# A change to a kernel

A Trainium2 kernel in raw Bass. Each change is traced through the code before it is run; then its result is given, and at the end why.

## The inputs

From the reference program:

~~~python
kernel_name = 'mk_adaln_d1_jaxref_r8_78a280'
~~~

The reference program's inputs, by name, type and shape:

~~~text
L0_attn_x: float32 [16, 256, 128]
L0_attn_time_decay: float32 [1, 1, 128]
L0_attn_time_first: float32 [1, 1, 128]
L0_attn_time_mix_k: float32 [1, 1, 128]
L0_attn_time_mix_v: float32 [1, 1, 128]
L0_attn_time_mix_r: float32 [1, 1, 128]
L0_attn_Wk: float32 [128, 128]
L0_attn_Wv: float32 [128, 128]
L0_attn_Wr: float32 [128, 128]
L0_attn_Wo: float32 [128, 128]
L0_ffn_gate_w: float32 [8, 128]
L0_ffn_w1: float32 [8, 512, 128]
L0_ffn_w2: float32 [8, 128, 512]
L0_ffn_w3: float32 [8, 512, 128]
L0_c: float32 [16, 128]
L0_wmod: float32 [128, 768]
~~~

## The kernel

This version passes the check below. Parts that the changes do not touch are left out, as marked.

~~~python
from contextlib import ExitStack
import concourse.bass as bass
from concourse import mybir
F32 = mybir.dt.float32
BF16 = mybir.dt.bfloat16
I32 = mybir.dt.int32
U32 = mybir.dt.uint32
ALU = mybir.AluOpType
ACT = mybir.ActivationFunctionType
AX_X = mybir.AxisListType.X
P = 128
B, T, C = 16, 256, 128
TOKENS = B * T
E, F = 8, 512
FB = F // P
CHUNK = 512
SEQS = CHUNK // T
TILES = CHUNK // P
NCH = TOKENS // CHUNK
PAIRT = 2 * TILES
REGION = TOKENS + P
DUMMY = E * REGION
# ... lines 23 to 29 stand in the diff
EPS = 1e-5
JITTER2 = 0.02
assert (2 * TOKENS + E * (P - 1)) // P <= NT and NT % RING == 0
def bc(ap, axis, n):
    u = ap.unsqueeze(axis)
    shape = list(u.shape)
    shape[axis] = n
    return u.to_broadcast(shape)
def block_program(nc, x_d, par_d, wproj_d, gatew_d, w1_d, w3_d, w2_d, cT_d, wmod_d, out_d):
    with ExitStack() as ctx:
        def sb(name, shape, dt=F32):
            return ctx.enter_context(nc.sbuf_tensor(name, shape, dt))
        sems = {}
        def S(name):
            if name not in sems:
                sems[name] = ctx.enter_context(nc.semaphore(name))
            return sems[name]
        rows_d = nc.dram_tensor("expert_rows", [DUMMY + P, ROW], F32, kind="Internal").ap()
        y_d = nc.dram_tensor("choice_rows", [2 * TOKENS, C], F32, kind="Internal").ap()
        gates_d = nc.dram_tensor("gate_scratch", [B, 2 * C], F32, kind="Internal").ap()
        bank = [ctx.enter_context(nc.psum_tensor(f"bank{i}", [P, 512], F32)) for i in range(8)]
# ... lines 51 to 58 stand in the diff
        ones8 = sb("ones8", [P, E])
        eps = sb("eps", [P, 1])
        par = sb("par", [P, 5])
        wproj = sb("wproj", [P, 4, C])
        wnow = sb("wnow", [P, 3, C])
        wprev = sb("wprev", [P, 3, C])
# ... lines 65 to 72 left out
        wmod = sb("wmod", [P, 6 * C])
        mods = sb("mods", [P, 4, B])
        gsign = sb("gsign", [B, 2 * C])
        gabs = sb("gabs", [B, 2 * C])
        graw = sb("graw", [B, 2 * C])
        gone = sb("gone", [B, 2 * C])
        gfix = sb("gfix", [B, 2 * C])
        gates = sb("gates", [P, B, 2, C])
# ... lines 81 to 86 stand in the diff
        thr = sb("thr", [P, TOKENS // P])
        pcol = sb("pcol", [P, 2])
        ids = sb("ids", [P, 2, TOKENS // P], I32)
        padrow = sb("padrow", [P, ROW])
        xs = sb("xs", [P, TOKENS // P, C])
        bn1 = sb("bn1", [P, TILES, 6])
# ... lines 93 to 109 stand in the diff
        sa_ = sb("state_a", [P, CHUNK + 1])
        sb_ = sb("state_b", [P, CHUNK + 1])
        num0 = sb("num0", [P, CHUNK])
        num = sb("num", [P, CHUNK])
        den0 = sb("den0", [P, CHUNK])
        den1 = sb("den1", [P, CHUNK])
        den = sb("den", [P, CHUNK])
        rabs = sb("rabs", [P, CHUNK])
        rexp = sb("rexp", [P, CHUNK])
        lden = sb("lden", [P, CHUNK])
# ... lines 120 to 126 stand in the diff
        pick = sb("pick", [P, 2, PAIRT, E])
        pbest = sb("pbest", [P, 2, PAIRT])
        hot = sb("hot", [P, 2, PAIRT, E])
        hots = sb("hots", [P, PAIRT, E], BF16)
        dif = sb("dif", [P, 2, PAIRT, E])
        mag = sb("mag", [P, 2, PAIRT, E])
        lim = sb("lim", [P, 2, PAIRT, E])
        keep = sb("keep", [P, 2, PAIRT, E])
        dexp = sb("dexp", [P, 2, PAIRT, E])
        kexp = sb("kexp", [P, 2, PAIRT, E])
        ksum = sb("ksum", [P, 2, PAIRT])
        base = sb("base", [P, E])
        pos = sb("pos", [P, PAIRT, E])
        hpos = sb("hpos", [P, 2, PAIRT, E])
        slot = sb("slot", [P, 2, PAIRT], I32)
# ... lines 142 to 146 left out
        padidx = sb("padidx", [P, E], I32)
# ... lines 148 to 155 left out
        table = sb("table", [1, 2, NT], I32)
        X = [sb(f"X{i}", [P, ROW]) for i in range(RING)]
        xT = [sb(f"xT{i}", [P, P]) for i in range(2)]
        sg = [sb(f"sg{i}", [P, F]) for i in range(2)]
        hh = [sb(f"hh{i}", [P, F]) for i in range(2)]
# ... lines 161 to 181 stand in the diff
            cut = 2 * TILES
            sp.dma_start(xs[:, 0:cut, :], xv[:, 0:cut, :]).then_inc(S("x_head"), 16)
            sp.dma_start(cT[:], cT_d).then_inc(S("cond_loaded"), 16)
            sp.dma_start(wmod[:], wmod_d).then_inc(S("cond_loaded"), 16)
            sp.dma_start(par[:], par_d).then_inc(S("par_loaded"), 16)
            sp.dma_start(wproj[:], wproj_d).then_inc(S("par_loaded"), 16)
            sp.dma_start(xs[:, cut:, :], xv[:, cut:, :]).then_inc(S("x_rest"), 16)
            sp.dma_start(gatew[:], gatew_d).then_inc(S("gatew_loaded"), 16)
            sp.wait_ge(S("gfix_ready"), 1)
            sp.dma_start(gates_d, gfix[:]).then_inc(S("gates_stored"), 16)
            sp.wait_ge(S("gates_stored"), 16)
            sp.dma_start(gates[:].rearrange("p b g c -> p (b g c)"),
                         gates_d.rearrange("b g -> (b g)").partition_broadcast(P)).then_inc(S("gates_loaded"), 16)
            sp.wait_ge(S("padrow_ready"), 2)
            sp.dma_start(rows_d[DUMMY:DUMMY + P, :], padrow[:]).then_inc(S("dummy_stored"), 16)
            sp.dma_start(w1[:], w1_d).then_inc(S("experts_loaded"), 16)
            sp.dma_start(w3[:], w3_d).then_inc(S("experts_loaded"), 16)
# ... lines 199 to 206 stand in the diff
                sp.dma_start(X[b][:], rows_d[bass.ds(row, P), :]).then_inc(S(f"tile_loaded{b}"), 16)
            for b in range(RING):
                load_tile(b, b)
            with sp.Fori(1, NT // RING, 1) as i:
                for b in range(RING):
                    sp.wait_ge(S(f"y_landed{b}"), i * 16)
                    load_tile(i * RING + b, b)
            for b in range(RING):
                sp.wait_ge(S(f"y_landed{b}"), 16 * NT // RING)
            yv = y_d.rearrange("(g k p) c -> p g k c", g=2, p=P)
            for c in range(NCH):
                for g in range(2):
                    sp.dma_start(ych[g][:, c * TILES:(c + 1) * TILES, :],
                                 yv[:, g, c * TILES:(c + 1) * TILES, :]).then_inc(S(f"y_loaded{c}"), 16)
            ov = out_d.rearrange("b (h p) c -> p (b h) c", p=P)
            for c in range(NCH):
                sp.wait_ge(S("out_ready"), c + 1)
                sp.dma_start(ov[:, c * TILES:(c + 1) * TILES, :],
                             xs[:, c * TILES:(c + 1) * TILES, :]).then_inc(S("out_stored"), 16)
            sp.wait_ge(S("out_stored"), 16 * NCH)
        @block.gpsimd
        def _(pool):
            pool.memset(ident[:], 0.0).then_inc(S("blank"), 1)
            pool.memset(before[:], 1.0).then_inc(S("blank"), 1)
            pool.memset(ones[:], 1.0).then_inc(S("ones_ready"), 1)
# ... lines 232 to 234 left out
            pool.affine_select(out=before[:], in_=before[:], compare_op=ALU.is_gt, fill=0.0, base=0,
                               pattern=[[1, P]], channel_multiplier=-1).then_inc(S("before_ready"), 1)
            fl = dict(allow_small_or_imprecise_dtypes=True)
            pool.iota(prio[:], [[-1, E]], base=E, channel_multiplier=0, **fl).then_inc(S("tables"), 1)
# ... lines 239 to 244 left out
            pool.iota(ids[:], [[TOKENS, 2], [P, TOKENS // P]], base=0, channel_multiplier=1).then_inc(S("ids_ready"), 1)
            pool.memset(padrow[:], 0.0).then_inc(S("padrow_ready"), 1)
            pool.wait_ge(S("padrow_ready"), 1)
            pool.iota(padrow[:, C:C + 1].bitcast(I32), [[0, 1]], base=NOWHERE, channel_multiplier=0)\
# ... lines 249 to 251 left out
            pool.tensor_tensor(wog[:], bc(wproj[:, 3, :], 1, B), gates[:, :, 0, :], ALU.mult)\
                .then_inc(S("wog_ready"), 1)
# ... lines 254 to 282 stand in the diff
                    rows_d, bass.IndirectOffsetOnAxis(ap=padidx[:, e:e + 1].bitcast(U32), axis=0),
                    padrow[:], None).then_inc(S("pads_landed"), 16)
            with pool.Fori(0, NT // RING, 1) as i:
                for b in range(RING):
                    pool.wait_ge(S("y_ready"), i * RING + (b + 1))
                    settle(pool)
                    pool.indirect_dma_start(
                        y_d, bass.IndirectOffsetOnAxis(ap=X[b][:, C:C + 1].bitcast(U32), axis=0), yy[b][:], None,
                        bounds_check=2 * TOKENS - 1, oob_is_err=False).then_inc(S(f"y_landed{b}"), 16)
        @block.tensor
        def _(pe):
            pe.wait_ge(S("cond_loaded"), 32)
            pe.wait_ge(S("csilu_ready"), 1)
            for n, j in enumerate((0, 1, 3, 4)):
                pe.matmul(pAttn[:, n * B:(n + 1) * B], wmod[:, j * C:(j + 1) * C], csilu[:], start=True, stop=True)
            for n, j in enumerate((2, 5)):
                m = pe.matmul(pBack[0:B, n * C:(n + 1) * C], csilu[:], wmod[:, j * C:(j + 1) * C],
# ... lines 300 to 302 left out
            def turn1(c, first=False):
                pe.wait_ge(S("xn_ready"), c + 1)
                if not first:
                    pe.wait_ge(S("hT_ready"), c)
                for k in range(TILES):
                    m = pe.transpose(pXn[:, k * P:(k + 1) * P], xn[:, k, :], ident[:])
                m.then_inc(S("xnT_ready"), 1)
            def project(c, n, dst, done):
                pe.matmul(seq2(dst[:]), wnow[:, n, :], hT[:, :, 1:], start=True, stop=False)
                pe.matmul(seq2(dst[:]), wprev[:, n, :], hT[:, :, 0:T], start=False, stop=True).then_inc(S(done), 1)
            def proj_k(c, first=False):
                pe.wait_ge(S("hT_ready"), c + 1)
                if not first:
                    pe.wait_ge(S("z_ready"), c)
                project(c, 0, pK, "k_ready")
            def proj_v(c, first=False):
                if not first:
                    pe.wait_ge(S("vprods_ready"), c)
                project(c, 1, pV, "v_ready")
            def proj_r(c, first=False):
# ... lines 323 to 371 stand in the diff
            proj_v(0, first=True)
            proj_r(0, first=True)
            pe.wait_ge(S("gatew_loaded"), 16)
# ... lines 375 to 387 stand in the diff
            m.then_inc(S("planT_ready"), 1)
            pe.wait_ge(S("table_ready"), 1)
            pe.wait_ge(S("experts_loaded"), 48)
            def turn_x(j, b, u, first=False):
# ... lines 392 to 394 left out
                pe.transpose(pXt[:, 0:P], X[b][:, 0:C], ident[:]).then_inc(S("tile_turned"), 1)
            def gate_up(j, b, first=False):
                off = pe.value_load(table[0:1, 1, bass.ds(j, 1)], min_val=0, max_val=(E - 1) * F)
# ... lines 398 to 400 left out
                pe.matmul(pGate[b % 2][:], xT[b % 2][:], w1[:, bass.ds(off, F)], start=True, stop=True)\
                    .then_inc(S("gate_ready"), 1)
                pe.matmul(pUp[b % 2][:], xT[b % 2][:], w3[:, bass.ds(off, F)], start=True, stop=True)\
# ... lines 404 to 422 left out
            def tile_step(s, b):
                flat = isinstance(s, int)
# ... lines 425 to 441 left out
        def _(act):
            act.preload_act_table_set("natural_log_exp_and_others")
            act.wait_ge(S("cond_loaded"), 32)
            act.activation(cexp[:], cT[:], ACT.Exp, scale=-1.0).then_inc(S("cexp_ready"), 1)
            act.wait_ge(S("par_loaded"), 32)
            act.activation(edecay[:], par[:, 0:1], ACT.Exp).then_inc(S("edecay_ready"), 1)
            act.wait_ge(S("eps_ready"), 1)
            def inv_std(c, mv, lnv, rstd, moments, logged, ready):
                act.wait_ge(S(moments), c + 1)
                act.activation(lnv[:], mv[:, :, 1], ACT.Ln, bias=eps[:, 0:1]).then_inc(S(logged), 1)
                act.wait_ge(S(logged), c + 1)
                act.activation(rstd[:], lnv[:], ACT.Exp, scale=-0.5).then_inc(S(ready), 1)
            def std1(c):
# ... lines 455 to 460 stand in the diff
                    act.wait_ge(S("r_ready"), c)
                for s in range(SEQS):
                    m = act.activation(hT[:, s, 1:], pXn[:, s * T:(s + 1) * T], ACT.Identity,
                                       scale=mods[:, 1, bass.ds(c * SEQS + s, 1)],
                                       bias=mods[:, 0, bass.ds(c * SEQS + s, 1)])
                m.then_inc(S("hT_ready"), 1)
            def modulate2(c):
                act.wait_ge(S("xn2T_ready"), c + 1)
                for s in range(SEQS):
                    m = act.activation(h2T[:, s * T:(s + 1) * T], pXn2[:, s * T:(s + 1) * T], ACT.Identity,
# ... lines 471 to 525 stand in the diff
                if not first:
                    act.wait_ge(S("up_ready"), j - 1)
                act.activation(xT[b % 2][:], pXt[:, 0:P], ACT.Copy).then_inc(S("xT_ready"), 1)
# ... lines 529 to 533 left out
            def weigh(j, b):
                act.wait_ge(S("down_ready"), j + 1)
                act.activation(yy[b][:], pY[:, 0:C], ACT.Copy, scale=X[b][:, C + 1:C + 2]).then_inc(S("y_ready"), 1)
            def tile_step(s, b):
                flat = isinstance(s, int)
                if not flat or s < NT:
                    silu(s, b, first=flat and s < 2)
                if not flat or s + 1 < NT:
                    take_x(s + 1, (b + 1) % RING, first=flat and s < 1)
                if not flat or s >= 2:
# ... lines 544 to 553 left out
        def _(dve):
# ... lines 555 to 559 left out
            dve.memset(ones8[:], 1.0).then_inc(S("edges_ready"), 1)
# ... lines 561 to 563 left out
            dve.reciprocal(cinv[:], cinv[:]).then_inc(S("cond"), 1)
            dve.wait_ge(S("cond"), 2)
            dve.tensor_tensor(csilu[:], cT[:], cinv[:], ALU.mult).then_inc(S("csilu_ready"), 1)
            def stats(c, bn, mv, told, ready):
                for k in range(TILES):
                    m = dve.bn_stats(bn[:, k, :], xs[:, bass.ds(c * TILES + k, 1), :])
                m.then_inc(S(told), 1)
                dve.wait_ge(S(told), c + 1)
                settle(dve)
                for k in range(TILES):
                    m = dve.bn_aggr(mv[:, k, :], bn[:, k, :])
                m.then_inc(S(ready), 1)
            def stats1(c):
# ... lines 577 to 598 stand in the diff
                m = dve.tensor_scalar_add(mods[:, m_, :], mp[:, m_, :], one)
            m.then_inc(S("mods_fixed"), 1)
            gp = pBack[0:B, 0:2 * C]
            dve.tensor_scalar(gsign[:], gp, 0.0, 2.0, ALU.is_ge, ALU.mult).then_inc(S("gate_parts"), 1)
            dve.tensor_copy(graw[:], gp).then_inc(S("gate_parts"), 1)
            dve.wait_ge(S("gate_parts"), 2)
            dve.scalar_tensor_tensor(gabs[:], graw[:], -1.0, graw[:], ALU.mult, ALU.max).then_inc(S("gate_parts"), 1)
            dve.tensor_scalar_add(gone[:], gsign[:], -1.0).then_inc(S("gate_parts"), 1)
            dve.wait_ge(S("gate_parts"), 4)
            dve.scalar_tensor_tensor(gfix[:], gabs[:], 0.25, gone[:], ALU.max, ALU.mult).then_inc(S("gfix_ready"), 1)
            dve.wait_ge(S("par_loaded"), 32)
            for n in range(3):
# ... lines 611 to 621 stand in the diff
                for s in range(SEQS):
                    m = dve.tensor_tensor_scan(pmax[:, s, 1:], wdecay[:, 0:1].to_broadcast([P, T]),
                                               pK[:, s * T:(s + 1) * T], NEG, ALU.add, ALU.max)
# ... lines 625 to 642 stand in the diff
                dve.wait_ge(S("a_ready"), c + 1)
                dve.tensor_tensor(num0[:], e1, sa_[:, 0:CHUNK], ALU.mult).then_inc(S("num0_ready"), 1)
                dve.wait_ge(S("den0_ready"), c + 1)
                dve.tensor_tensor(den1[:], den0[:], e2, ALU.add).then_inc(S("den1_ready"), 1)
                dve.wait_ge(S("num0_ready"), c + 1)
                dve.wait_ge(S("vprods_ready"), c + 1)
                dve.tensor_tensor(num[:], num0[:], ev[:], ALU.add).then_inc(S("num_ready"), 1)
                dve.wait_ge(S("den1_ready"), c + 1)
# ... lines 651 to 702 stand in the diff
                    dve.tensor_tensor(xc, xc, til(pAttn[:]), ALU.add).then_inc(S("x1_ready"), 1)
# ... lines 704 to 741 stand in the diff
                m.then_inc(S("plan_step"), 1)
                dve.wait_ge(S("plan_step"), made[0])
            dve.tensor_scalar(padidx[:], base[:], pcol[:, 0:1], None, ALU.add).then_inc(S("pads_ready"), 1)
            link(dve.tensor_tensor(cnt[:], base[:], ereg[:], ALU.subtract))
            link(dve.tensor_tensor(more[:], bc(cnt[:], 2, TOKENS // P), bc(thr[:], 1, E), ALU.is_gt))
            link(dve.tensor_reduce(ntile[:], more[:], AX_X, ALU.add))
            link(dve.tensor_tensor_scan(tend[:], ones8[:], ntile[:], 0.0, ALU.mult, ALU.add))
            link(dve.tensor_tensor(tstart[:], tend[:], ntile[:], ALU.subtract))
            link(dve.tensor_scalar(started[:], tstart[:], pcol[:, 0:1], None, ALU.is_le))
            link(dve.tensor_scalar(ended[:], tend[:], pcol[:, 0:1], None, ALU.is_le))
            link(dve.tensor_tensor(inside[:], started[:], ended[:], ALU.subtract))
            link(dve.scalar_tensor_tensor(rbase[:], tstart[:], -float(P), ereg[:], ALU.mult, ALU.add))
            link(dve.tensor_scalar(rowv[:], rbase[:], pcol[:, 1:2], None, ALU.add))
            link(dve.tensor_tensor(prod[:, 0, :], inside[:], rowv[:], ALU.mult))
            link(dve.tensor_tensor(prod[:, 1, :], inside[:], eoff[:], ALU.mult))
            link(dve.tensor_reduce(sums[:], prod[:], AX_X, ALU.add))
            dve.tensor_copy(plan[:, 1:2], sums[:, 1:2])
            dve.scalar_tensor_tensor(plan[:, 0:1], ended[:, E - 1:E], float(DUMMY), sums[:, 0:1],
                                     ALU.mult, ALU.add).then_inc(S("plan_ready"), 1)
# ... lines 761 to 763 left out
            def hidden(j, b, first=False):
# ... lines 765 to 768 left out
                dve.tensor_tensor(hh[b % 2][:], sg[b % 2][:], pUp[b % 2][:], ALU.mult).then_inc(S("h_ready"), 1)
# ... lines 770 to 778 left out
            with dve.Fori(0, NT // RING - 1, 1) as i:
                for u in range(RING):
                    hidden(i * RING + (RING + u), u)
                    take_h(i * RING + (RING + u - 1), (u + RING - 1) % RING)
# ... lines 783 to 798 stand in the diff
    import numpy as np
    import concourse.bacc as bacc
    from concourse.bass_utils import run_bass_kernel_spmd
    a = np.asarray
    arrays = {
        "x": a(L0_attn_x),
        "par": np.stack([a(v).reshape(-1) for v in (L0_attn_time_decay, L0_attn_time_first, L0_attn_time_mix_k,
# ... lines 806 to 810 left out
        "w2": a(L0_ffn_w2).reshape(E, C, FB, P).transpose(3, 0, 2, 1).reshape(P, E * F),
# ... lines 812 to 822 left out
~~~

## The check

Each version is built for the chip and then run in the instruction-level simulator with its race detector on. The run must end, and the outputs must be finite and agree with the reference within bounds. A version can fail by a data race, a semaphore race, a deadlock, NaN or inf, wrong values, a read of memory that it has not written, or a refusal by the build. The simulator fills memory that was never written with NaN and refuses most reads of bytes that still belong to an earlier tile.

## Change 1, to the kernel above

~~~diff
--- before.py
+++ after.py
@@ -23,7 +23,7 @@
 ROW = C + 2
 NT = 72
 RING = 8
-PAIR_DMAS = 16 * 2 * TILES
+PAIR_DMAS = 16 * 2 * PAIRT
 NEG = -1e38
 DROP = -3e38
 NOWHERE = 1 << 20
@@ -51,8 +51,8 @@
         pK, pV, pR, pXn, pXn2, pBack, pAttn, pSmall = bank
         pGate, pUp, pHt, pXt, pY = bank[0:2], bank[2:4], bank[4:6], bank[6], bank[7]
         pLogit = pSmall[:, 0:TILES * E]
-        pRank = pSmall[:, 64:64 + PAIRT * E]
-        pCount = pSmall[:, 192:192 + E]
+        pRank = pAttn[:, 0:PAIRT * E]
+        pCount = pAttn[:, 128:128 + E]
         ident = sb("ident", [P, P])
         before = sb("before", [P, P], BF16)
         ones = sb("ones", [P, P], BF16)
@@ -81,6 +81,7 @@
         wog = sb("wog", [P, B, C])
         edecay = sb("edecay", [P, 1])
         wdecay = sb("wdecay", [P, 1])
+        first_neg = sb("first_neg", [P, 1])
         prio = sb("prio", [P, E])
         ereg = sb("ereg", [P, E])
         eoff = sb("eoff", [P, E])
@@ -93,17 +94,18 @@
         mv1 = sb("mv1", [P, TILES, 2])
         lnv1 = sb("lnv1", [P, TILES])
         rstd1 = sb("rstd1", [P, TILES])
+        shift1 = sb("shift1", [P, TILES])
         bn2 = sb("bn2", [P, TILES, 6])
         mv2 = sb("mv2", [P, TILES, 2])
         lnv2 = sb("lnv2", [P, TILES])
         rstd2 = sb("rstd2", [P, TILES])
+        shift2 = sb("shift2", [P, TILES])
         xn = sb("xn", [P, TILES, C])
         xn2 = sb("xn2", [P, TILES, C])
         hT = sb("hT", [P, SEQS, T + 1])
         h2T = sb("h2T", [P, CHUNK])
         pmax = sb("pmax", [P, SEQS, T + 1])
         z = sb("z", [P, CHUNK])
-        arg = sb("arg", [P, 4, CHUNK])
         fac = sb("fac", [P, 4, CHUNK])
         fv = sb("fv", [P, CHUNK])
         ev = sb("ev", [P, CHUNK])
@@ -120,7 +122,7 @@
         garg = sb("garg", [P, CHUNK])
         gfac = sb("gfac", [P, CHUNK])
         yT = sb("yT", [P, CHUNK])
-        hrow = sb("hrow", [P, 2, 2, TILES, ROW])
+        hrow = sb("hrow", [P, 2, 2, 2, TILES, ROW])
         LL = sb("LL", [P, 2, PAIRT, E])
         top = sb("top", [P, 2, PAIRT])
         eq = sb("eq", [P, 2, PAIRT, E])
@@ -161,21 +163,27 @@
         hhT = [sb(f"hhT{i}", [P, F]) for i in range(2)]
         yy = [sb(f"yy{i}", [P, C]) for i in range(RING)]
         ych = [w[:].rearrange("p (k c) -> p k c", c=C) for w in (w1, w3)]
-        fsum = sb("fsum", [P, 2, TILES, C])
-        fgat = sb("fgat", [P, 2, TILES, C])
-        f1, e1, f2, e2 = (fac[:, i, :] for i in range(4))
+        f1, f2, e1, e2 = (fac[:, i, :] for i in range(4))
         seq2 = lambda ap: ap.rearrange("p (s t) -> p s t", s=SEQS)
         til = lambda ap: ap.rearrange("p (k c) -> p k c", k=TILES)
         def settle(eng):
             eng.sem_inc(S(f"settled_{eng.engine.name}"), 1)
         block = ctx.enter_context(nc.Block())
-        def front(eng, step):
-            step(0, 0)
-            with eng.Fori(0, (NCH - 2) // 2, 1) as i:
-                step(i * 2 + 1, 1)
-                step(i * 2 + 2, 0)
-            step(NCH - 1, 1)
-            step(NCH, 0)
+        def front(step):
+            step.loop = 0
+            for c in range(2):
+                step(c)
+            with step.engine.Fori(0, (NCH - 4) // 2, 1) as i:
+                step.loop = i
+                step(i * 2 + 2)
+                step(i * 2 + 3, odd=True)
+            for c in range(NCH - 2, NCH + 1):
+                step(c, odd=c == NCH - 1)
+        def step_kind(c):
+            flat = isinstance(c, int)
+            return flat and c == 0, not flat or c < NCH - 1, not flat or c < NCH - 2, not flat or c < NCH
+        def pair_of(c, loop, odd):
+            return (c - 3) // 2 if isinstance(c, int) else loop
         @block.sync
         def _(sp):
             xv = x_d.rearrange("b (h p) c -> p (b h) c", p=P)
@@ -199,8 +207,7 @@
             sp.dma_start(w2[:], w2_d).then_inc(S("experts_loaded"), 16)
             sp.wait_ge(S("dummy_stored"), 16)
             sp.wait_ge(S("pads_landed"), 16 * E)
-            sp.wait_ge(S("rows_landed0"), PAIR_DMAS * NCH // 2)
-            sp.wait_ge(S("rows_landed1"), PAIR_DMAS * NCH // 2)
+            sp.wait_ge(S("rows_landed"), PAIR_DMAS * NCH // 2)
             sp.wait_ge(S("table_ready"), 1)
             def load_tile(j, b):
                 row = sp.value_load(table[0:1, 0, bass.ds(j, 1)], min_val=0, max_val=DUMMY)
@@ -254,29 +261,26 @@
             pool.wait_ge(S("ids_ready"), 1)
             def address(q):
                 for h in range(2):
-                    pool.tensor_copy(hrow[:, h, :, :, C].bitcast(I32),
-                                     ids[:, :, bass.ds(q * PAIRT + h * TILES, TILES)]).then_inc(S(f"dest_ready{h}"), 1)
-            def scatter(q):
-                for h in range(2):
-                    pool.wait_ge(S(f"dest_ready{h}"), q + 1)
+                    m = pool.tensor_copy(hrow[:, q % 2, h, :, :, C].bitcast(I32),
+                                         ids[:, :, q * PAIRT + h * TILES:q * PAIRT + (h + 1) * TILES])
+                m.then_inc(S("dest_ready"), 1)
+            address(0)
+            address(1)
+            for q in range(NCH // 2):
                 pool.wait_ge(S("slots_ready"), q + 1)
                 pool.wait_ge(S("rows_ready"), q * 2 + 2)
-                settle(pool)
+                if q == 0:
+                    pool.wait_ge(S("dest_ready"), 2)
                 for h in range(2):
                     for k in range(TILES):
                         for g in range(2):
                             t = h * TILES + k
                             pool.indirect_dma_start(
                                 rows_d, bass.IndirectOffsetOnAxis(ap=slot[:, g, t:t + 1].bitcast(U32), axis=0),
-                                hrow[:, h, g, k, :], None).then_inc(S(f"rows_landed{h}"), 16)
-            address(0)
-            with pool.Fori(0, NCH // 2 - 1, 1) as q:
-                scatter(q)
-                for h in range(2):
-                    pool.wait_ge(S(f"rows_landed{h}"), q * PAIR_DMAS + PAIR_DMAS)
-                settle(pool)
-                address(q + 1)
-            scatter(NCH // 2 - 1)
+                                hrow[:, q % 2, h, g, k, :], None).then_inc(S("rows_landed"), 16)
+                if q + 2 < NCH // 2:
+                    pool.wait_ge(S("rows_landed"), PAIR_DMAS * (q + 1))
+                    address(q + 2)
             pool.wait_ge(S("pads_ready"), 1)
             for e in range(E):
                 pool.indirect_dma_start(
@@ -323,49 +327,51 @@
                 if not first:
                     pe.wait_ge(S("garg_ready"), c)
                 project(c, 2, pR, "r_ready")
-            def step(c, parity):
-                is0 = isinstance(c, int) and c == 0
-                last = isinstance(c, int) and c >= NCH - 1
-                ends = isinstance(c, int) and c == NCH
-                if not last:
+            def ranks(q):
+                pe.wait_ge(S("hots_ready"), q + 1)
+                hv = hots[:].rearrange("p t e -> p (t e)")
+                pe.matmul(pRank, before[:], hv, start=True, stop=False)
+                for d in range(1, PAIRT):
+                    m = pe.matmul(pRank[:, d * E:], ones[:], hv[:, 0:(PAIRT - d) * E],
+                                  start=False, stop=d == PAIRT - 1)
+                for t in range(PAIRT):
+                    m = pe.matmul(pCount, ones[:], hots[:, t, :], start=t == 0, stop=t == PAIRT - 1)
+                m.then_inc(S("ranks_ready"), 1)
+            def step(c, odd=False):
+                is0, has1, has2, has = step_kind(c)
+                if has1:
                     turn1(c + 1)
+                    proj_k(c + 1)
                 if not is0:
                     pe.wait_ge(S("xn2_ready"), c)
                     for k in range(TILES):
                         m = pe.transpose(pXn2[:, k * P:(k + 1) * P], xn2[:, k, :], ident[:])
                     m.then_inc(S("xn2T_ready"), 1)
-                if not last:
-                    proj_k(c + 1)
+                if odd:
+                    ranks(pair_of(c, step.loop, odd))
+                if has1:
+                    proj_v(c + 1)
                 if not is0:
                     pe.wait_ge(S("h2T_ready"), c)
                     for k in range(TILES):
                         m = pe.matmul(pLogit[:, k * E:(k + 1) * E], h2T[:, k * P:(k + 1) * P], gatew[:],
                                       start=True, stop=True)
                     m.then_inc(S("logits_ready"), 1)
+                    if not (isinstance(c, int) and c == 1):
+                        pe.wait_ge(S("rows_ready"), c - 1)
                     for k in range(TILES):
                         m = pe.transpose(pBack[:, k * P:(k + 1) * P], h2T[:, k * P:(k + 1) * P], ident[:])
                     m.then_inc(S("back_ready"), 1)
-                if not last:
-                    proj_v(c + 1)
+                if has1:
                     proj_r(c + 1)
-                if not ends:
+                if has:
                     pe.wait_ge(S("yT_ready"), c + 1)
                     for k in range(TILES):
                         m = pe.matmul(pAttn[:, k * P:(k + 1) * P], yT[:, k * P:(k + 1) * P],
                                       wog[:, bass.ds(c * SEQS + k // (TILES // SEQS), 1), :],
                                       start=True, stop=True)
                     m.then_inc(S("attn_ready"), 1)
-                if parity == 0 and not is0:
-                    q1 = c // 2 if isinstance(c, int) else step.pairs + 1
-                    pe.wait_ge(S("hots_ready"), q1)
-                    hv = hots[:].rearrange("p t e -> p (t e)")
-                    pe.matmul(pRank, before[:], hv, start=True, stop=False)
-                    for d in range(1, PAIRT):
-                        m = pe.matmul(pRank[:, d * E:], ones[:], hv[:, 0:(PAIRT - d) * E],
-                                      start=False, stop=d == PAIRT - 1)
-                    for t in range(PAIRT):
-                        m = pe.matmul(pCount, ones[:], hots[:, t, :], start=t == 0, stop=t == PAIRT - 1)
-                    m.then_inc(S("ranks_ready"), 1)
+            step.engine = pe
             pe.wait_ge(S("proj_ready"), 1)
             turn1(0, first=True)
             proj_k(0, first=True)
@@ -375,13 +381,8 @@
             pe.wait_ge(S("wog_ready"), 1)
             pe.wait_ge(S("before_ready"), 1)
             pe.wait_ge(S("ones_ready"), 1)
-            step(0, 0)
-            with pe.Fori(0, (NCH - 2) // 2, 1) as i:
-                step.pairs = i
-                step(i * 2 + 1, 1)
-                step(i * 2 + 2, 0)
-            step(NCH - 1, 1)
-            step(NCH, 0)
+            front(step)
+            ranks(NCH // 2 - 1)
             pe.wait_ge(S("plan_ready"), 1)
             for n in range(2):
                 m = pe.transpose(pSmall[0:1, 256 + n * NT:256 + (n + 1) * NT], plan[0:NT, n:n + 1], ident[0:NT, 0:NT])
@@ -455,6 +456,27 @@
                 inv_std(c, mv1, lnv1, rstd1, "moments1_ready", "lnv1_ready", "rstd1_ready")
             def std2(c):
                 inv_std(c, mv2, lnv2, rstd2, "moments2_ready", "lnv2_ready", "rstd2_ready")
+            def norm(c, dst, rstd, shift, ready):
+                for k in range(TILES):
+                    m = act.activation(dst[:, k, :], xs[:, bass.ds(c * TILES + k, 1), :], ACT.Identity,
+                                       scale=rstd[:, k:k + 1], bias=shift[:, k:k + 1])
+                m.then_inc(S(ready), 1)
+            def norm1(c):
+                act.wait_ge(S("shift1_ready"), c + 1)
+                norm(c, xn, rstd1, shift1, "xn_ready")
+            def norm2(c):
+                act.wait_ge(S("shift2_ready"), c + 1)
+                norm(c, xn2, rstd2, shift2, "xn2_ready")
+            def decay_factors(c, pos, z_ready):
+                plus, minus = ((edecay[:, 0:1], wdecay[:, 0:1]), (par[:, 1:2], first_neg[:, 0:1]))[pos]
+                if pos == 0:
+                    act.wait_ge(S("z_ready"), c + 1)
+                act.activation(fac[:, 2 * pos, :], z[:], ACT.Relu, bias=plus)
+                act.activation(fac[:, 2 * pos + 1, :], z[:], ACT.Relu, scale=-1.0, bias=minus)\
+                    .then_inc(S("args_ready"), 1)
+                act.wait_ge(S("args_ready"), c * 2 + (pos + 1))
+                act.activation(fac[:, 2 * pos:2 * pos + 2, :], fac[:, 2 * pos:2 * pos + 2, :], ACT.Exp, scale=-1.0)\
+                    .then_inc(S("facs_ready"), 1)
             def modulate1(c, first=False):
                 act.wait_ge(S("xnT_ready"), c + 1)
                 if not first:
@@ -471,55 +493,59 @@
                                        scale=mods[:, 3, bass.ds(c * SEQS + s, 1)],
                                        bias=mods[:, 2, bass.ds(c * SEQS + s, 1)])
                 m.then_inc(S("h2T_ready"), 1)
-            def step(c, parity):
-                is0 = isinstance(c, int) and c == 0
-                last = isinstance(c, int) and c >= NCH - 1
-                ends = isinstance(c, int) and c == NCH
-                if not last:
-                    std1(c + 1)
+            def step(c, odd=False):
+                is0, has1, has2, has = step_kind(c)
+                if has1:
+                    norm1(c + 1)
+                if has:
+                    decay_factors(c, 0, "z_ready")
                 if not is0:
                     std2(c - 1)
-                if not ends:
-                    act.wait_ge(S("args_ready"), c * 2 + 1)
-                    act.activation(fac[:, 0:2, :], arg[:, 0:2, :], ACT.Exp, scale=-1.0).then_inc(S("facs_ready"), 1)
-                    act.wait_ge(S("args_ready"), c * 2 + 2)
-                    act.activation(fac[:, 2:4, :], arg[:, 2:4, :], ACT.Exp).then_inc(S("facs_ready"), 1)
+                if has:
+                    decay_factors(c, 1, "z_ready")
+                if not is0:
+                    norm2(c - 1)
+                if has1:
+                    modulate1(c + 1)
+                if has:
                     act.wait_ge(S("r_ready"), c + 1)
                     act.activation(rabs[:], pR[:], ACT.Abs).then_inc(S("rabs_ready"), 1)
                     act.wait_ge(S("rabs_ready"), c + 1)
                     act.activation(rexp[:], rabs[:], ACT.Exp, scale=-1.0).then_inc(S("rexp_ready"), 1)
-                if not last:
-                    modulate1(c + 1)
                 if not is0:
                     modulate2(c - 1)
-                if not ends:
+                if odd:
+                    likely(pair_of(c, step.loop, odd))
+                if has:
                     act.wait_ge(S("den_ready"), c + 1)
                     act.activation(lden[:], den[:], ACT.Ln).then_inc(S("lden_ready"), 1)
-                if not is0:
-                    act.wait_ge(S("back_ready"), c)
-                    half = (parity + 1) % 2
-                    sent = (c - 1) // 2 if isinstance(c, int) else step.pairs
-                    act.wait_ge(S(f"dest_ready{half}"), sent + 1)
-                    for g in range(2):
-                        m = act.activation(hrow[:, half, g, :, 0:C], til(pBack[:]), ACT.Copy)
-                    m.then_inc(S("rows_ready"), 1)
-                if not ends:
                     act.wait_ge(S("garg_ready"), c + 1)
                     act.activation(gfac[:], garg[:], ACT.Exp).then_inc(S("gfac_ready"), 1)
-                if parity == 0 and not is0:
-                    q1 = c // 2 if isinstance(c, int) else step.pairs + 1
-                    act.wait_ge(S("dif_ready"), q1)
-                    act.activation(dexp[:], dif[:], ACT.Exp).then_inc(S("dexp_ready"), 1)
+                if has2:
+                    std1(c + 2)
+                if not is0:
+                    flat = isinstance(c, int)
+                    pair = (c - 1) // 2 if flat else step.loop + int(odd)
+                    half = (c - 1) % 2 if flat else int(not odd)
+                    parity = pair % 2 if flat else step.loop * -1 + 1 if odd else step.loop
+                    act.wait_ge(S("back_ready"), c)
+                    act.wait_ge(S("dest_ready"), pair + 1)
+                    for g in range(2):
+                        m = act.activation(hrow[:, bass.ds(parity, 1), half, g, :, 0:C].squeeze(1), til(pBack[:]),
+                                           ACT.Copy)
+                    m.then_inc(S("rows_ready"), 1)
+            def likely(q):
+                act.wait_ge(S("dif_ready"), q + 1)
+                act.activation(dexp[:], dif[:], ACT.Exp).then_inc(S("dexp_ready"), 1)
+            step.engine = act
             std1(0)
+            norm1(0)
             act.wait_ge(S("mods_fixed"), 1)
             modulate1(0, first=True)
-            step(0, 0)
-            with act.Fori(0, (NCH - 2) // 2, 1) as i:
-                step.pairs = i
-                step(i * 2 + 1, 1)
-                step(i * 2 + 2, 0)
-            step(NCH - 1, 1)
-            step(NCH, 0)
+            std1(1)
+            act.wait_ge(S("edges_ready"), 1)
+            front(step)
+            likely(NCH // 2 - 1)
             act.preload_act_table(ACT.Silu)
             def take_x(j, b, first=False):
                 act.wait_ge(S("tile_turned"), j + 1)
@@ -577,22 +603,19 @@
                 stats(c, bn1, mv1, "stats1", "moments1_ready")
             def stats2(c):
                 stats(c, bn2, mv2, "stats2", "moments2_ready")
-            def norm(c, dst, mv, rstd, ready):
-                for k in range(TILES):
-                    m = dve.tensor_scalar(dst[:, k, :], xs[:, bass.ds(c * TILES + k, 1), :], mv[:, k, 0:1],
-                                          rstd[:, k:k + 1], ALU.subtract, ALU.mult)
-                m.then_inc(S(ready), 1)
-            def norm1(c, first=False):
-                dve.wait_ge(S("rstd1_ready"), c + 1)
-                if not first:
-                    dve.wait_ge(S("xnT_ready"), c)
-                norm(c, xn, mv1, rstd1, "xn_ready")
-            def norm2(c):
-                dve.wait_ge(S("rstd2_ready"), c + 1)
-                norm(c, xn2, mv2, rstd2, "xn2_ready")
+            def shift(c, sh, mv, rstd, known, ready):
+                dve.wait_ge(S(known), c + 1)
+                dve.scalar_tensor_tensor(sh[:], mv[:, :, 0], -1.0, rstd[:], ALU.mult, ALU.mult)\
+                    .then_inc(S(ready), 1)
+            def shift1_(c, first=False):
+                if not first:
+                    dve.wait_ge(S("xn_ready"), c)
+                shift(c, shift1, mv1, rstd1, "rstd1_ready", "shift1_ready")
+            def shift2_(c):
+                shift(c, shift2, mv2, rstd2, "rstd2_ready", "shift2_ready")
             dve.wait_ge(S("x_head"), 16)
             stats1(0)
-            norm1(0, first=True)
+            shift1_(0, first=True)
             dve.wait_ge(S("mods_ready"), 1)
             mp = pAttn[:, 0:4 * B].rearrange("p (m b) -> p m b", m=4)
             for m_, one in ((0, 0.0), (1, 1.0), (2, 0.0), (3, 1.0)):
@@ -611,11 +634,14 @@
                 m = dve.tensor_scalar(wnow[:, n, :], wproj[:, n, :], par[:, 2 + n:3 + n], None, ALU.mult)
             m.then_inc(S("wnow_ready"), 1)
             dve.wait_ge(S("edecay_ready"), 1)
+            dve.tensor_scalar(first_neg[:], par[:, 1:2], -1.0, None, ALU.mult).then_inc(S("wdecay_ready"), 1)
             dve.tensor_scalar(wdecay[:], edecay[:], -1.0, None, ALU.mult).then_inc(S("wdecay_ready"), 1)
             dve.wait_ge(S("wnow_ready"), 1)
             dve.tensor_tensor(wprev[:], wproj[:, 0:3, :], wnow[:], ALU.subtract).then_inc(S("proj_ready"), 1)
+            stats1(1)
+            shift1_(1)
             dve.wait_ge(S("edges_ready"), 1)
-            dve.wait_ge(S("wdecay_ready"), 1)
+            dve.wait_ge(S("wdecay_ready"), 2)
             dve.wait_ge(S("tables"), 7)
             def decay_args(c):
                 dve.wait_ge(S("k_ready"), c + 1)
@@ -625,18 +651,14 @@
                 m.then_inc(S("pmax_ready"), 1)
                 dve.wait_ge(S("pmax_ready"), c + 1)
                 dve.tensor_tensor(seq2(z[:]), seq2(pK[:]), pmax[:, :, 0:T], ALU.subtract).then_inc(S("z_ready"), 1)
-                dve.wait_ge(S("z_ready"), c + 1)
-                dve.tensor_scalar(arg[:, 0, :], z[:], edecay[:, 0:1], 0.0, ALU.add, ALU.max)
-                dve.tensor_scalar(arg[:, 1, :], z[:], par[:, 1:2], 0.0, ALU.add, ALU.max).then_inc(S("args_ready"), 1)
-                dve.tensor_scalar(arg[:, 2, :], z[:], edecay[:, 0:1], 0.0, ALU.add, ALU.min)
-                dve.tensor_scalar(arg[:, 3, :], z[:], par[:, 1:2], 0.0, ALU.add, ALU.min).then_inc(S("args_ready"), 1)
             def recur(c):
-                dve.wait_ge(S("facs_ready"), c * 2 + 2)
+                dve.wait_ge(S("facs_ready"), c * 2 + 1)
                 dve.wait_ge(S("v_ready"), c + 1)
                 dve.tensor_tensor(fv[:], f2, pV[:], ALU.mult).then_inc(S("fv_ready"), 1)
                 dve.tensor_tensor_scan(sb_[:, 1:], f1, f2, 0.0, ALU.mult, ALU.add).then_inc(S("b_ready"), 1)
                 dve.wait_ge(S("fv_ready"), c + 1)
                 dve.tensor_tensor_scan(sa_[:, 1:], f1, fv[:], 0.0, ALU.mult, ALU.add).then_inc(S("a_ready"), 1)
+                dve.wait_ge(S("facs_ready"), c * 2 + 2)
                 dve.tensor_tensor(ev[:], e2, pV[:], ALU.mult).then_inc(S("vprods_ready"), 1)
                 dve.wait_ge(S("b_ready"), c + 1)
                 dve.tensor_tensor(den0[:], e1, sb_[:, 0:CHUNK], ALU.mult).then_inc(S("den0_ready"), 1)
@@ -651,52 +673,60 @@
                 dve.wait_ge(S("rexp_ready"), c + 1)
                 dve.scalar_tensor_tensor(den[:], rexp[:], 1.0, den1[:], ALU.add, ALU.mult).then_inc(S("den_ready"), 1)
             ROUTE = 18
-            def route(q, c1):
-                n = [0]
+            def route_link(q, at):
+                n = [at]
                 def link(m):
                     n[0] += 1
                     m.then_inc(S("route_step"), 1)
                     dve.wait_ge(S("route_step"), q * ROUTE + n[0])
-                L1, L2 = LL[:, 0], LL[:, 1]
-                def choose(g):
-                    link(dve.tensor_reduce(top[:, g, :], LL[:, g], AX_X, ALU.max))
-                    link(dve.tensor_tensor(eq[:, g], LL[:, g], bc(top[:, g, :], 2, E), ALU.is_equal))
-                    link(dve.tensor_tensor(pick[:, g], eq[:, g], bc(prio[:], 1, PAIRT), ALU.mult))
-                    link(dve.tensor_reduce(pbest[:, g, :], pick[:, g], AX_X, ALU.max))
-                    link(dve.tensor_tensor(hot[:, g], pick[:, g], bc(pbest[:, g, :], 2, E), ALU.is_equal))
-                choose(0)
-                link(dve.scalar_tensor_tensor(L2, hot[:, 0], DROP, L1, ALU.mult, ALU.add))
-                choose(1)
+                return link
+            flat2 = lambda t: t[:].rearrange("p g t e -> p (g t) e")
+            topb = bc(top[:].rearrange("p g t -> p (g t)"), 2, E)
+            L1, L2 = LL[:, 0], LL[:, 1]
+            def choose(q, g):
+                link = route_link(q, 5 * g)
+                if g:
+                    link(dve.scalar_tensor_tensor(L2, hot[:, 0], DROP, L1, ALU.mult, ALU.add))
+                link(dve.tensor_reduce(top[:, g, :], LL[:, g], AX_X, ALU.max))
+                link(dve.tensor_tensor(eq[:, g], LL[:, g], bc(top[:, g, :], 2, E), ALU.is_equal))
+                link(dve.tensor_tensor(pick[:, g], eq[:, g], bc(prio[:], 1, PAIRT), ALU.mult))
+                link(dve.tensor_reduce(pbest[:, g, :], pick[:, g], AX_X, ALU.max))
+                link(dve.tensor_tensor(hot[:, g], pick[:, g], bc(pbest[:, g, :], 2, E), ALU.is_equal))
+                if not g:
+                    return
                 dve.tensor_tensor(hots[:], hot[:, 0], hot[:, 1], ALU.add).then_inc(S("hots_ready"), 1)
-                flat = lambda t: t[:].rearrange("p g t e -> p (g t) e")
-                topb = bc(top[:].rearrange("p g t -> p (g t)"), 2, E)
-                dve.tensor_tensor(flat(dif), flat(LL), topb, ALU.subtract).then_inc(S("dif_ready"), 1)
-                link(dve.scalar_tensor_tensor(flat(mag), flat(LL), -1.0, flat(LL), ALU.mult, ALU.max))
-                link(dve.tensor_tensor(flat(lim), flat(mag), topb, ALU.max))
+                dve.tensor_tensor(flat2(dif), flat2(LL), topb, ALU.subtract).then_inc(S("dif_ready"), 1)
+                link(dve.scalar_tensor_tensor(flat2(mag), flat2(LL), -1.0, flat2(LL), ALU.mult, ALU.max))
+                link(dve.tensor_tensor(flat2(lim), flat2(mag), topb, ALU.max))
                 dve.wait_ge(S("dif_ready"), q + 1)
-                link(dve.scalar_tensor_tensor(flat(keep), flat(lim), -JITTER2, flat(dif), ALU.mult, ALU.is_le))
-                dve.wait_ge(S("dexp_ready"), q + 1)
-                link(dve.tensor_tensor(kexp[:], keep[:], dexp[:], ALU.mult))
-                link(dve.tensor_reduce(ksum[:], kexp[:], AX_X, ALU.add))
-                for h in range(2):
-                    dve.wait_ge(S(f"dest_ready{h}"), q + 1)
-                for h in range(2):
-                    dve.reciprocal(hrow[:, h, :, :, C + 1], ksum[:, :, h * TILES:(h + 1) * TILES])
+                link(dve.scalar_tensor_tensor(flat2(keep), flat2(lim), -JITTER2, flat2(dif), ALU.mult, ALU.is_le))
+            def place(q):
+                link = route_link(q, 14)
+                if isinstance(q, int) and q == NCH // 2 - 1:
+                    dve.wait_ge(S("rows_landed"), PAIR_DMAS * q)
+                else:
+                    dve.wait_ge(S("dest_ready"), q + 2)
                 dve.wait_ge(S("ranks_ready"), q + 1)
                 link(dve.tensor_tensor(pos[:], pRank.rearrange("p (t e) -> p t e", e=E), bc(base[:], 1, PAIRT),
                                        ALU.add))
                 dve.tensor_tensor(base[:], base[:], pCount, ALU.add).then_inc(S("ranks_read"), 1)
                 link(dve.tensor_tensor(hpos[:], hot[:], bc(pos[:], 1, 2), ALU.mult))
+                dve.wait_ge(S("dexp_ready"), q + 1)
+                link(dve.tensor_tensor(kexp[:], keep[:], dexp[:], ALU.mult))
+                link(dve.tensor_reduce(ksum[:], kexp[:], AX_X, ALU.add))
+                settle(dve)
+                parity = q % 2 if isinstance(q, int) else q
+                for h in range(2):
+                    dve.reciprocal(hrow[:, bass.ds(parity, 1), h, :, :, C + 1].squeeze(1),
+                                   ksum[:, :, h * TILES:(h + 1) * TILES])
                 with nc.allow_low_precision(reason="row numbers are whole and under 2**24"):
                     dve.tensor_reduce(slot[:], hpos[:], AX_X, ALU.add).then_inc(S("slots_ready"), 1)
                 dve.wait_ge(S("ranks_read"), q + 1)
-                assert n[0] == ROUTE
-            def step(c, parity):
-                is0 = isinstance(c, int) and c == 0
-                last = isinstance(c, int) and c >= NCH - 1
-                ends = isinstance(c, int) and c == NCH
-                if not last:
-                    stats1(c + 1)
+            def step(c, odd=False):
+                is0, has1, has2, has = step_kind(c)
+                q = pair_of(c, step.loop, odd)
+                if has:
+                    decay_args(c)
                 if not is0:
                     dve.wait_ge(S("attn_ready"), c)
                     xc = xs[:, bass.ds((c - 1) * TILES, TILES), :]
@@ -704,38 +734,43 @@
                     dve.wait_ge(S("x1_ready"), c)
                     settle(dve)
                     stats2(c - 1)
-                if not ends:
-                    decay_args(c)
-                if not last:
-                    norm1(c + 1)
-                if not is0:
-                    norm2(c - 1)
-                if not ends:
+                if odd:
+                    choose(q, 0)
+                if not is0:
+                    shift2_(c - 1)
+                if odd:
+                    choose(q, 1)
+                if has:
                     recur(c)
+                if odd:
+                    place(q)
+                if is0:
+                    dve.wait_ge(S("x_rest"), 16)
+                if has2 and not odd:
+                    stats1(c + 2)
+                if has:
                     dve.wait_ge(S("lden_ready"), c + 1)
                     dve.scalar_tensor_tensor(garg[:], pR[:], 0.0, lden[:], ALU.min, ALU.subtract)\
                         .then_inc(S("garg_ready"), 1)
                 if not is0:
-                    half = (parity + 1) % 2
+                    half = (c - 1) % 2 if isinstance(c, int) else int(not odd)
                     dve.wait_ge(S("logits_ready"), c)
                     dve.tensor_copy(LL[:, 0, half * TILES:(half + 1) * TILES, :],
                                     pLogit.rearrange("p (t e) -> p t e", e=E)).then_inc(S("logits_read"), 1)
+                if has2 and odd:
+                    stats1(c + 2)
+                if has:
+                    dve.wait_ge(S("gfac_ready"), c + 1)
+                    dve.tensor_tensor(yT[:], num[:], gfac[:], ALU.mult).then_inc(S("yT_ready"), 1)
+                if has2:
+                    shift1_(c + 2)
+                if not is0:
                     dve.wait_ge(S("logits_read"), c)
-                if not ends:
-                    dve.wait_ge(S("gfac_ready"), c + 1)
-                    if not is0:
-                        dve.wait_ge(S("attn_ready"), c)
-                    dve.tensor_tensor(yT[:], num[:], gfac[:], ALU.mult).then_inc(S("yT_ready"), 1)
-                if parity == 0 and not is0:
-                    route(c // 2 - 1 if isinstance(c, int) else step.pairs, c)
-            step(0, 0)
-            dve.wait_ge(S("x_rest"), 16)
-            with dve.Fori(0, (NCH - 2) // 2, 1) as i:
-                step.pairs = i
-                step(i * 2 + 1, 1)
-                step(i * 2 + 2, 0)
-            step(NCH - 1, 1)
-            step(NCH, 0)
+            step.engine = dve
+            front(step)
+            for g in range(2):
+                choose(NCH // 2 - 1, g)
+            place(NCH // 2 - 1)
             made = [0]
             def link(m):
                 made[0] += 1
@@ -783,16 +818,15 @@
             take_h(NT - 1, NT - 1)
             for c in range(NCH):
                 ks = slice(c * TILES, (c + 1) * TILES)
-                b = c % 2
+                y0, y1 = (y[:, ks, :] for y in ych)
                 dve.wait_ge(S(f"y_loaded{c}"), 32)
-                dve.tensor_tensor(fsum[:, b], ych[0][:, ks, :], ych[1][:, ks, :], ALU.add).then_inc(S("fsum"), 1)
-                dve.wait_ge(S("fsum"), c + 1)
+                dve.tensor_tensor(y0, y0, y1, ALU.add).then_inc(S("ysum"), 1)
+                dve.wait_ge(S("ysum"), c + 1)
                 gb = bc(gates[:, c * SEQS:(c + 1) * SEQS, 1, :], 2, TILES // SEQS)
-                dve.tensor_tensor(fgat[:, b].rearrange("p (s k) c -> p s k c", s=SEQS),
-                                  fsum[:, b].rearrange("p (s k) c -> p s k c", s=SEQS), gb, ALU.mult)\
-                    .then_inc(S("fgat"), 1)
-                dve.wait_ge(S("fgat"), c + 1)
-                dve.tensor_tensor(xs[:, ks, :], xs[:, ks, :], fgat[:, b], ALU.add).then_inc(S("out_ready"), 1)
+                y0s = y0.rearrange("p (s k) c -> p s k c", s=SEQS)
+                dve.tensor_tensor(y0s, y0s, gb, ALU.mult).then_inc(S("ygated"), 1)
+                dve.wait_ge(S("ygated"), c + 1)
+                dve.tensor_tensor(xs[:, ks, :], xs[:, ks, :], y0, ALU.add).then_inc(S("out_ready"), 1)
 def kernel(L0_attn_x, L0_attn_time_decay, L0_attn_time_first, L0_attn_time_mix_k, L0_attn_time_mix_v,
            L0_attn_time_mix_r, L0_attn_Wk, L0_attn_Wv, L0_attn_Wr, L0_attn_Wo, L0_ffn_gate_w, L0_ffn_w1,
            L0_ffn_w2, L0_ffn_w3, L0_c, L0_wmod):
~~~

### Trace

1. Hunks in order.
- `PAIR_DMAS` goes from 128 to 16·2·8 = 256.
- `pRank` and `pCount` move from `pSmall` (bank 7) to `pAttn` (bank 6), columns 0:64 and 128:136.
- New SBUF tensors `first_neg`, `shift1`, `shift2`; `arg` is removed.
- `hrow` gains a parity axis; `fsum` and `fgat` are removed; `fac` order becomes f1, f2, e1, e2.
- `front`, `step_kind`, `pair_of`: steps 0 and 1 flat, a loop of 2 trips (c = 2,3 and 4,5), then 6, 7 (odd), 8.
- SP waits on one `rows_landed` for 1024.
- Pool: unrolled scatter, one `dest_ready`, `address(q + 2)` after `rows_landed`.
- PE: `ranks`, reordered `step`, new `rows_ready` wait.
- ACT: `norm1/2`, `decay_factors`, `likely`, reordered `step`.
- DVE: `shift1_/2_`, `first_neg`, extra `stats1(1)`, `route` split into `choose` and `place`, in-place final sum.

2. Does `PAIR_DMAS` fit? Each pair issues 2·4·2 = 16 DMAs of 16 = 256; four pairs give 1024 = 256·8//2. Pool waits 256 and 512 before issuing the next pair, so those counts are whole. DVE's `place(3)` waits 768; pair 3 cannot be issued before `slots_ready` 4, which follows that wait. The counts agree.

3. Odd steps. `front` marks c = 3, 5 and 7 odd. `pair_of` gives loop 0, loop 1, and (7−3)//2 = 2; pair 3 runs in the tail. Parity inside the loop: c = 2 gives pair 0, parity 0; c = 3 pair 1, parity 1; c = 4 pair 1, parity 1; c = 5 pair 2, parity 0. In `place`, q = 0, 1 as register equals q % 2. Indices are consistent.

4. `route_step`: `choose(q, 0)` makes links 1 to 5, `choose(q, 1)` starts at 5 and makes 1+5+3 = 9, reaching 14, `place` makes 4, reaching 18 = `ROUTE`.

5. Start-up: can the prologue finish? ACT runs `std1(0)`, `norm1(0)` (waits `shift1_ready` 1, given by `shift1_(0, first=True)`), `modulate1(0)`, `std1(1)`. DVE's `stats1(1)` reads xs tiles 4 to 7, inside `cut` = 8 of `x_head`. It rewrites `mv1` after `shift1_(0)` read it, with the `stats1` wait between. `std1(1)` rewrites `rstd1` after `norm1(0)` read it, with the `lnv1_ready` self-wait in between. `shift1_(1)` waits `xn_ready` 1 before overwriting `shift1`. No cycle here.

6. `first_neg` and `wdecay` on ACT. `decay_factors(0, 0)` waits `z_ready` 1, which DVE raises after `wait_ge(wdecay_ready, 2)`; both writes precede the reads.

7. `dest_ready` counts. `address(0)` and `address(1)` give 1 and 2, `address(2)` and `address(3)` give 3 and 4. `place(0)` waits 2, `place(1)` waits 3, `place(2)` waits 4. Value 3 needs pair 0 scattered: `slots_ready` 1 from step 3 and `rows_ready` 2 from ACT step 2. ACT step 5 waits 3, step 7 waits 4, which needs `slots_ready` 2 (DVE step 5) and `rows_ready` 4. All are reachable. `slot` is rewritten in `place(q)` only after `dest_ready` q+2, which implies pair q−1 landed.

8. The pool scatter of pair 2 reads column C of `hrow[:, 0]`, written by `address(2)` on the same engine. The pool itself waits `dest_ready` only at q = 0, but `slots_ready` 3 comes after `place(2)` waited `dest_ready` 4. Pair 3: `slots_ready` 4 follows `place(2)` in DVE order too. The removed `settle(pool)` separated waits from DMAs only inside the old loop; the code is now flat.

9. Bank 6: does `ranks` overwrite `pAttn` before DVE reads the attention output? PE step 2 writes `pAttn` (`attn_ready` 3). DVE step 3 waits `attn_ready` 3, adds, waits `x1_ready`, then `choose` raises `hots_ready` 1, which `ranks(0)` waits on. Ordered. The next attention matmul in PE step 3 waits `yT_ready` 4, raised after `place(0)` ends with `wait_ge(ranks_read, 1)`. Ordered. Tail: `ranks(3)` follows `hots_ready` 4, after DVE step 8's add. Accumulation: `pRank` starts with `start=True`, finishes its group, then `pCount` starts; the Trainium skill, "PSUM — Partial Sum Buffer", states that a first matmul clears bits and not data, so `pRank` survives.

10. Bank 7, `pLogit`. PE step c writes logits after `h2T_ready` c. The previous read is DVE's copy in step c−1, closed by `wait_ge(logits_read, c−1)` at the end of that step; DVE step c then raises `shift2_ready` c, ACT `xn2_ready`, PE `xn2T_ready`, ACT `h2T_ready`. Ordered. `LL` half 0 is rewritten in step 3 after `choose(0, 1)`, whose links completed; `dexp` reads `dif`, not `LL`.

11. `xn` overwrite: the old `xnT_ready` wait is gone. `norm1(c+1)` in ACT step c follows `modulate1(c)`, which waited `xnT_ready` c+1. `xn2`: `norm2(c−1)` follows `modulate2(c−2)`, which waited `xn2T_ready` c−1. `pXn2` write: `xn2_ready` c comes from ACT after `modulate2(c−2)` in its FIFO queue; `h2T_ready` was also waited by PE in step c−1. `h2T` rewrite in step c: ACT waited `back_ready` c−1 at the end of step c−1. `pBack`: new `rows_ready` c−1 wait.

12. `fac`: ACT step c writes `fac[:, 0:2]` after `z_ready` c+1, raised in DVE step c after `recur(c−1)` and later waits such as `gfac_ready`, which depend on `den`. The last reads of e1 and e2 feed `num0`, `den1`, waited in `recur`. `z`: DVE step c+1 rewrites it; ACT's second Relu pair read it, closed by `facs_ready` 2c+2. The first Relu has no increment, but the second follows it on the FIFO queue and ACT waits `args_ready`. Values: relu(z+e) and relu(−z−e), each under exp(−·), equal the old max and min forms; f1, f2 use `edecay`, e1, e2 use `par[:, 1:2]`, matching the new order.

13. Steady-state cycles. PE step c: `turn1(c+1)` needs ACT's `norm1(c+1)`, first in its step; `proj_k(c+1)` needs `hT_ready` c+2 from `modulate1(c+1)`, which ACT runs after `norm2(c−1)`. That needs `shift2_ready` c from DVE, needing `attn_ready` c from PE step c−1 and `std2`. At odd c, `choose(q, 0)` needs no other engine. `ranks` needs `hots_ready`, raised before `recur`. `recur(c)` needs `v_ready` c+1 from step c−1. `place` needs `dexp_ready` from `likely`, after `modulate2(c−1)`, which needs `xn2T_ready` c, after `proj_k`. `proj_r(c+1)` needs `garg_ready` c+1, after `lden`; ACT gives `lden` after `likely`. `std1(c+2)` needs `stats1(c+2)`, before DVE's `gfac` wait or just after `garg`; `gfac` precedes `std1`. No cycle.

14. `pR` bank: ACT reads it for `rabs`, DVE for `garg` after `lden_ready`, itself after `rexp`. `pK`: `proj_k(c+1)` waits `z_ready` c+1. `rstd1` rewrite in `std1(c+2)` follows `norm1(c+1)`; `mv1` rewrite follows `shift1_(c+1)` with waits between. `shift2` rewrite waits `rstd2_ready` c, after `norm2(c−2)` on ACT. `stats1(2)` follows `x_rest`.

15. Final sum in place on `ych`: each step is waited by `ysum` and `ygated`; chunks are disjoint. The reciprocals into column C+1 precede the `slots_ready` reduce in DVE's FIFO, and parity q%2 was freed by `dest_ready` q+2. SBUF: `hrow` grows 8320 bytes, while `arg`, `fsum`, `fgat` free 16 KiB. Whether the builder accepts `step.loop * -1 + 1` as a register offset is not shown in printed lines.

16. Weighing: counts agree, no cycle turned up, and each removed wait has a replacing chain. The riskiest new access is `ranks` writing bank 6 between attention uses; `pe.wait_ge(S("hots_ready"), q + 1)` closes it before, and `dve.wait_ge(S("ranks_read"), q + 1)` ahead of `yT_ready` closes it after. The version should pass.

Verdict before the run: it passes the check (chance of passing: 62 in 100).

### Result

The version passed the check.

## Why change 1 passed

A near version failed with a data race:

~~~text
PsumBankConflict: PSUM bank conflict (core 0): PE WRITE(bank7) and the earlier DVE READ(bank7) both use PSUM bank 7, partitions 0-31, and nothing orders them: the earlier instruction is DVE instruction #173 and engine PE is only synchronized with DVE instructions through #166.
Prior Instruction I-3981 : DVE TensorTensor wait:S[route_step]>=R[DVE_tmp_3978] out=[dt.float32@base_set:[[8, 128], [1, 8]]] in=[dt.float32@base_set:[[8, 128], [1, 8]], dt.float32@bank7_set+192:[[512, 128], [1, 8]]] op=AluOpType.add  update:S[ranks_read]++1
[cut]
~~~

From that version to this one:

~~~diff
--- before.py
+++ after.py
@@ -52,6 +52,6 @@
         pGate, pUp, pHt, pXt, pY = bank[0:2], bank[2:4], bank[4:6], bank[6], bank[7]
         pLogit = pSmall[:, 0:TILES * E]
-        pRank = pSmall[:, 64:64 + PAIRT * E]
-        pCount = pSmall[:, 192:192 + E]
+        pRank = pAttn[:, 0:PAIRT * E]
+        pCount = pAttn[:, 128:128 + E]
         ident = sb("ident", [P, P])
         before = sb("before", [P, P], BF16)
~~~

The rule comes from the message and from the Trainium skill, "PSUM — Partial Sum Buffer", which agree: two engines on one bank and quadrant need a semaphore between them, even on disjoint columns.

In the near version `pCount` is `pSmall[:, 192:192 + E]`, in bank 7 with `pLogit`. I-3981 is `dve.tensor_tensor(base[:], base[:], pCount, ALU.add)` in `place`. The PE write is not named; it is likely the `pLogit` matmul of the same odd step. PE runs `ranks`, then `proj_v`, which waits `vprods_ready`, then the logits after `h2T_ready`. Neither wait follows `place`. The numbers fit: `ev` as #166, then `den0`, `num0`, `den1`, `num`, `den`, `pos`, and `base` as #173. In the kernel before change 1, `ranks` came after the logits, and the next logits waited on a chain through `norm2`, which followed `wait_ge(S("ranks_read"), q + 1)`.

This version puts `pRank` and `pCount` in `pAttn`, bank 6. `ranks` waits `hots_ready`, which DVE raises after its `attn_ready` add and the `x1_ready` wait. The next attention matmul waits `yT_ready`, which DVE raises after `dve.wait_ge(S("ranks_read"), q + 1)`. Bank 7 now holds only the logits during the steps, and PE's wait on `h2T_ready`, at the end of step 10's chain from `shift2_ready`, guards those. The chip was not run.

The trace in hindsight. Step 9 decided it; its counts hold. It did not ask what bank 7 would have suffered had the ranks stayed there.

Step 7 is false for q = 3: "only after `dest_ready` q+2". `dest_ready` ends at 4, and `place(3)` waits `rows_landed` 768 instead. Step 15's "freed by `dest_ready` q+2" fails the same way: for q = 3, parity 1 is freed by `dest_ready` 4, for which `place(2)` already waited.

Step 8 guessed the purpose of `settle(pool)`, and its "only inside the old loop" is false: the `settle(pool)` in `scatter` also ran in the flat call `scatter(NCH // 2 - 1)`, and the second one stood before `address(q + 1)`, which issues copies and no DMA. Steps 11, 12 and 15 leaned on queue order for completion; the race detector accepted that, which settles nothing about the chip. The result settles step 15's doubt: the build accepts `step.loop * -1 + 1`.

To carry over. When a change reorders a matmul whose result shares a PSUM bank with another tensor, find the next PE write to any column of that bank and check that one of its waits follows the last VectorE or ScalarE read there.
